# A change to a kernel

A Trainium2 kernel in raw Bass. Each change is traced through the code before it is run; then its result is given, and at the end why.

## The inputs

The reference program's inputs, by name, type and shape:

~~~text
x: float32 [64, 64, 256]
ctx_512: float32 [64, 64, 64]
L0_attn_Wq: float32 [256, 2048]
L0_attn_Wk: float32 [256, 2048]
L0_attn_Wv: float32 [256, 4096]
L0_attn_Wo: float32 [4096, 256]
L0_attn_Wa: float32 [256, 16]
L0_attn_Wb: float32 [256, 16]
L0_attn_qcw: float32 [2048, 4]
L0_attn_qcb: float32 [2048]
L0_attn_kcw: float32 [2048, 4]
L0_attn_kcb: float32 [2048]
L0_attn_vcw: float32 [4096, 4]
L0_attn_vcb: float32 [4096]
L0_ffn_w1: float32 [1024, 256]
L0_ffn_b1: float32 [1024]
L0_ffn_w2: float32 [256, 1024]
L0_ffn_b2: float32 [256]
~~~

## The kernel

This version passes the check below. Parts that the changes do not touch are left out, as marked.

~~~python
from contextlib import ExitStack
import numpy as np
import concourse.bass as bass
from concourse import mybir
ALU = mybir.AluOpType
ACT = mybir.ActivationFunctionType
F32 = mybir.dt.float32
F16 = mybir.dt.float16
AX_X = mybir.AxisListType.X
ds = bass.ds
P = 128
T = 64
E = 256
NB = 64
GT = 512
G = NB * T // GT
NP = GT // P
NH = 16
DK = 128
CD = 64
F = 1024
FB = F // P
WS = 64.0
D8 = 8
BL = 32
AHEAD = 4
NHEADS = G * NH
# ... lines 28 to 33 left out
C_REP = 384
C_GM = C_REP + 256
# ... lines 36 to 50 left out
def build(nc, x, ctxT, ctxR, wall, wo, wab, cw, w1, b1, w2, b2, cst, out):
    ctx = ExitStack()
    with ctx:
        def sb(name, shape, dt=F32):
            return ctx.enter_context(nc.sbuf_tensor(name, shape, dt))
        def sem(name):
            return ctx.enter_context(nc.semaphore(name))
        WH = sb("WH", [P, 2, NH * 512], F16)
        WL = sb("WL", [P, 2, NH * 512], F16)
        WO = sb("WO", [P, 2 * NH, E])
        SCR = sb("SCR", [P, 8192])
        CST = sb("CST", [P, NCST])
        CW = sb("CW", [P, NH, 20])
        AB32 = sb("AB32", [P, 2, 32])
        ABH = sb("ABH", [P, 2, 32], F16)
        ABL = sb("ABL", [P, 2, 32], F16)
        W1 = sb("W1", [P, 2, F], F16)
        W2 = sb("W2", [P, FB, E], F16)
        B1 = sb("B1", [P, FB])
        B2 = sb("B2", [P, E])
        XP = sb("XP", [P, 2, NP, E])
        XN = sb("XN", [P, 2, NP, E])
# ... lines 73 to 82 stand in the diff
        Y = sb("Y", [P, 4, GT])
        KQ = sb("KQ", [P, 2, 2, GT])
        SQ = sb("SQ", [P, GT])
        NEG = sb("NEG", [P, NP, BL])
        U0S = sb("U0S", [P, NP, T])
        M = sb("M", [P, 2, NP, T])
        KN = sb("KN", [P, 2, BL])
# ... lines 90 to 92 left out
        RI = sb("RI", [P, BL])
        KNL = sb("KNL", [P, BL])
# ... lines 95 to 101 stand in the diff
        NBAT = G * 2
        XHD = dram("XHD", [G, P, 4, GT], F16)
        EQD = dram("EQD", [G, P, NH, 256])
        BED = dram("BED", [P, G * 64])
# ... lines 106 to 110 left out
        X1D = dram("X1D", [G, P, NP, E])
        def scr(lo, n):
            return SCR[:, lo:lo + n]
        V = XN[:, 0].rearrange("p a e -> p (a e)").rearrange("p (b t) -> p b t", t=GT)
        VW = XN[:, 1]
        ZG = XV[:, :, :].rearrange("p c t -> p (c t)").bitcast(F32).rearrange("p (n h) -> p n h", h=32)
        XKF = XK[:, :, :].rearrange("p c t -> p (c t)").bitcast(F32)
# ... lines 118 to 125 stand in the diff
        TERN = Y[:, :, :].rearrange("p b t -> p (b t)")
        GEX = Y[:, 0:2, :].rearrange("p k (n h) -> p k n h", h=NH)
        LTA = Y[:, 2, :].rearrange("p (n h) -> p n h", h=NH)
        LTM = Y[:, 3, :].rearrange("p (n h) -> p n h", h=NH)
        LP = scr(0, 1024).rearrange("p (j i) -> p j i", j=BL)
        LPD = scr(0, 1024 + BL + 1)[:, 0:BL * (BL + 1)].rearrange("p (j i) -> p j i", j=BL)[:, :, 0]
        LY = scr(1024, 1024).rearrange("p (j i) -> p j i", j=BL)
        LYD = scr(1024, 1024 + BL + 1)[:, 0:BL * (BL + 1)].rearrange("p (j i) -> p j i", j=BL)[:, :, 0]
        LT_ = scr(2048, 1024)
        PGK = [scr(3072 + 512 * i, 512) for i in range(2)]
        PGV = [scr(4096 + 512 * i, 512).rearrange("p (a k t) -> p a k t", a=NP, k=2) for i in range(2)]
        PGVF = [scr(4096 + 512 * i, 512) for i in range(2)]
        EN = [scr(5120 + 512 * i, 512).rearrange("p (l t) -> p l t", t=T) for i in range(2)]
# ... lines 139 to 152 stand in the diff
        BANK = [ctx.enter_context(nc.psum_tensor(f"PS{i}", [P, GT], F32)) for i in range(8)]
        PJ = BANK[0:4]
        CH, VWB = BANK[4], BANK[5]
        AC = BANK[6:8]
        psN = CH[:, 0:128].rearrange("p (a t) -> p a t", a=NP)
# ... lines 158 to 175 stand in the diff
        LW = [S[f"ld_w{n}"] for n in range(4)]
        def start_counts(eng, who):
            for n in owned[who].split():
                eng.sem_inc(S[n], 1)
        def at(count):
            return count + 1
# ... lines 182 to 184 left out
        def pairs(h, per=1, more=0):
# ... lines 186 to 215 left out
        def _(sp):
# ... lines 217 to 392 left out
                if ph == 2 and exists(back(k, 8)):
                    load_query_sums(back(k, 8))
# ... lines 395 to 445 stand in the diff
                for p in range(NP):
                    for n in range(2):
                        pool.wait_ge(S["dec_exp"], at(8 * g + 2 * p + n + 1))
                        eq = EQB[g % 2][:, 8 * n:8 * n + 8, p, :]
                        nc.gpsimd.tensor_tensor(eq, eq, CST[:, C_MQ:C_MQ + 64][:, None, :].broadcast_to([P, 8, T]), ALU.mult).then_inc(S["masked"], 1)
            def lanes_begin(k):
                def done(n):
                    pool.wait_ge(S["lane"], batches(k, LANE_OPS, n))
                pool.wait_ge(S["ld_lp"], batches(k, 64, 64))
                pool.wait_ge(S["ld_bl"], batches(k, 64, 64))
                pool.nop(nofuse=True)
                nc.gpsimd.tensor_scalar(KD[:, :], LPD, 1e-24, None, ALU.max).then_inc(S["lane"], 1)
# ... lines 458 to 460 left out
                nc.gpsimd.tensor_tensor(RI[:, :], KD[:, :], MHALF[:, :], ALU.pow).then_inc(S["lane"], 1)
# ... lines 462 to 465 left out
                nc.gpsimd.tensor_tensor(KNL[:, :], KD[:, :], RI[:, :], ALU.mult).then_inc(S["lane"], 1)
                done(5)
                nc.gpsimd.tensor_tensor(RI[:, :], RI[:, :], RI[:, :], ALU.mult).then_inc(S["lane"], 1)
                done(6)
                nc.gpsimd.tensor_tensor(RI[:, :], RI[:, :], BLN[:, :], ALU.mult).then_inc(S["lane"], 1)
                done(7)
                nc.gpsimd.tensor_tensor(LP, LP, RI[:, :][:, :, None].broadcast_to([P, BL, BL]), ALU.mult).then_inc(S["lane"], 1)
# ... lines 473 to 479 left out
                nc.gpsimd.tensor_tensor(LY[:, j + 1:BL, 0:m], LY[:, j + 1:BL, 0:m], t, ALU.subtract).then_inc(S["lane"], 1)
            def lanes_end(k):
                pool.wait_ge(S["lane"], batches(k, LANE_OPS, LANE_OPS - 3))
                nc.gpsimd.tensor_tensor(LY, LY, RI[:, :][:, :, None].broadcast_to([P, BL, BL]), ALU.mult).then_inc(S["lane"], 1)
                pool.wait_ge(S["ld_ql"], batches(k, 16, 16))
                pool.nop(nofuse=True)
                nc.gpsimd.tensor_scalar(QL[:, :], QL[:, :], 1e-24, None, ALU.max).then_inc(S["lane"], 1)
                pool.wait_ge(S["lane"], batches(k, LANE_OPS, LANE_OPS - 1))
                nc.gpsimd.tensor_tensor(QNL[:, :], QL[:, :], MHALF[:, :], ALU.pow).then_inc(S["lane"], 1)
            def squares(k):
                pool.wait_ge(S["silu2"], heads(k, 1, 1))
                pool.wait_ge(S["qs_mm"], heads(k))
                nc.gpsimd.tensor_tensor(SQ[:, :], KQ[:, k[1] % 2, 1, :], KQ[:, k[1] % 2, 1, :], ALU.mult).then_inc(S["sq"], 1)
            def step(v, k):
# ... lines 494 to 500 left out
                    if ph == 7:
                        lanes_end(kb)
# ... lines 503 to 521 stand in the diff
            A_ = nc.scalar
            def split(n):
                act.wait_ge(LW[n % 4], 16 * (n // 4 + 1))
                A_.activation(WH[:, n // 4, (n % 4) * 2048:(n % 4 + 1) * 2048], SCR[:, (n % 4) * 2048:(n % 4 + 1) * 2048],
                              ACT.Copy, scale=WS).then_inc(S["w_hi"], 1)
# ... lines 527 to 588 left out
            def step(v, k):
# ... lines 590 to 609 left out
                if exists(v):
                    silu_v(v, 1)
# ... lines 612 to 637 stand in the diff
            V_ = nc.vector
            dve.wait_ge(S["ld_const"], 80)
            V_.tensor_copy(ABH[:, :, :], AB32[:, :, :]).then_inc(S["conv_scaled"], 1)
            cwv = CW[:, :, :].rearrange("p h (b n) -> p (h b) n", n=5)[:, :, 0:4]
            V_.tensor_scalar(cwv, cwv, 1.0 / WS, None, ALU.mult).then_inc(S["conv_scaled"], 1)
            dve.wait_ge(S["conv_scaled"], 2)
            V_.tensor_tensor(ABL[:, :, :], AB32[:, :, :], ABH[:, :, :], ALU.subtract).then_inc(S["conv_scaled"], 1)
            V_.memset(XB[:, :, :, GT:GT + 1], 0.0).then_inc(S["conv_scaled"], 1)
# ... lines 646 to 662 stand in the diff
                    dve.wait_ge(S["xh_done"], at(2 * g + c + 1))
                    V_.tensor_tensor(XB[:, s, 2 + c, 0:GT], PJ[2 * s + c][:, :], XB[:, s, c, 0:GT], ALU.subtract).then_inc(S["xl_done"], 1)
            def gates_in(g):
                dve.wait_ge(S["gate_mm"], at(g + 1))
                V_.tensor_copy(ZG[:, NP * g:NP * g + NP, :], BANK[4 + g % 2][:, 0:128].rearrange("p (a n) -> p a n", a=NP)).then_inc(S["z_done"], 1)
            for g in range(G):
                s = g % 2
                dve.wait_ge(S[f"ld_x{s}"], at(16 * (g // 2) + 16))
                pair_stats("ln_step", 13 * g, XP[:, s])
                norm_stats("ln_step", 13 * g)
# ... lines 673 to 749 left out
                V_.tensor_tensor(M[:, v[1] % 2], psU, T1[u][:, l0:l0 + 4, :], ALU.mult).then_inc(S["m_done"], 1)
# ... lines 751 to 757 left out
            def residual(g):
                dve.wait_ge(S["out_mm"], at(g * NH + NH))
                dve.wait_ge(S["ld_xa"], at(g * 16 + 16))
                for n in range(2):
                    xv = XP[:, 0, 2 * n:2 * n + 2, :].rearrange("p a e -> p (a e)")
                    V_.tensor_tensor(xv, AC[n][:, :], xv, ALU.add).then_inc(S["xa_done"], 1)
            def step(v, k):
# ... lines 765 to 778 left out
                if exists(k):
                    for m in (1, 2, 3):
# ... lines 781 to 853 stand in the diff
            mm = nc.tensor.matmul
            pe.wait_ge(S["ld_const"], 80)
            pe.wait_ge(S["conv_scaled"], 4)
            def transposes(g):
# ... lines 858 to 861 left out
                for c in range(2):
                    for p in range(NP):
                        ins = nc.tensor.transpose(PJ[2 * s + c][:, P * p:P * p + P], XN[:, s, p, P * c:P * c + P], ident)
                    ins.then_inc(S["tr_done"], 1)
            def gates(g):
# ... lines 867 to 870 left out
                for p in range(NP):
                    for n in range(2):
                        k = 0
                        for c in range(2):
                            for xi, wt in ((c, ABH), (2 + c, ABH), (c, ABL)):
                                o = P * p + 1 - n
                                ins = mm(BANK[4 + s][:, 32 * p + 16 * n:32 * p + 16 * n + 16], XB[:, s, xi, o:o + P], wt[:, c, 16 * n:16 * n + 16],
# ... lines 878 to 885 left out
            for g in range(G):
                for p in range(NP):
                    n0 = NP * g + p
                    pe.wait_ge(S["rhq_done"], at(n0 + 1))
                    if n0 >= 2:
                        pe.wait_ge(S["dec_exp"], at(2 * n0 - 2))
                    for n in range(2):
                        mm(PJ[2 * (p % 2) + n][:, :], CST[:, C_LE:C_LE + 128], RHQ[p % 2][:, 8 * n:8 * n + 8, :].rearrange("p a t -> p (a t)"),
# ... lines 894 to 900 stand in the diff
                pe.wait_ge(S[f"conv{b}"], heads(h, 3))
                n = 0
                w0 = (h[1] % NH) * 512 + WCOL[b]
                for c in range(2):
                    for wt, xi in ((WH, c), (WH, 2 + c), (WL, c)):
                        ins = mm(PJ[b][:, :], wt[:, c, w0:w0 + P], xb[:, xi, :], start=(n == 0), stop=(n == 5))
                        n += 1
                ins.then_inc(S[f"proj{b}"], 1)
            def values(w, half):
                if half == 0:
                    pe.wait_ge(S["silu0"], heads(w, 1, 1))
                    pe.wait_ge(S["silu1"], heads(w, 1, 1))
                pe.wait_ge(S["vw_ev"], heads(w, 2, half))
                for i in range(2):
                    a = 2 * half + i
                    for n in range(2):
                        ins = mm(VWB[:, E * i:E * i + E], V[:, n, P * a:P * a + P], WO[:, 2 * (w[1] % NH) + n, :], start=(n == 0), stop=(n == 1))
# ... lines 918 to 923 left out
            def off_diagonal(v):
# ... lines 925 to 928 left out
                for a in range(NP):
                    for n in range(2):
                        r = 64 * n
                        ins = mm(psN[r + 32:r + 64, a, :], PGV[s][r:r + 32, a, 0, 32:64], EN[u][r:r + 32, l0 + a, 0:32],
# ... lines 933 to 1012 left out
            pe.wait_ge(S["conv0"], at(3 * NHEADS))
            pe.wait_ge(S["conv1"], at(3 * NHEADS))
            pe.wait_ge(S["conv2"], at(3 * NHEADS))
            pe.wait_ge(S["conv3"], at(3 * NHEADS))
# ... lines 1017 to 1097 stand in the diff
    import concourse.bacc as _bacc
# ... lines 1099 to 1101 left out
    x = a["x"].reshape(G, NP, P, E).transpose(0, 2, 1, 3)
    c = a["ctx_512"]
    ctxT = c.reshape(G, 8 * T, CD).transpose(0, 2, 1)
    ctxR = c.reshape(G, 8, T, CD).transpose(0, 2, 1, 3)
    wq = a["L0_attn_Wq"].reshape(E, NH, DK)
    wk = a["L0_attn_Wk"].reshape(E, NH, DK)
    wv = a["L0_attn_Wv"].reshape(E, NH, 2 * DK)
# ... lines 1109 to 1118 left out
    b2 = _np.broadcast_to(a["L0_ffn_b2"][None, :], (P, E))
# ... lines 1120 to 1131 left out
~~~

## The check

Each version is built for the chip and then run in the instruction-level simulator with its race detector on. The run must end, and the outputs must be finite and agree with the reference within bounds. A version can fail by a data race, a semaphore race, a deadlock, NaN or inf, wrong values, a read of memory that it has not written, or a refusal by the build. The simulator fills memory that was never written with NaN and refuses most reads of bytes that still belong to an earlier tile.

## Change 1, to the kernel above

~~~diff
--- before.py
+++ after.py
@@ -73,10 +73,10 @@
         XB = sb("XB", [P, 2, 4, GT + 1], F16)
         XV = sb("XV", [P, 4, GT], F16)
         XK = sb("XK", [P, 4, GT], F16)
-        STT6 = sb("STT6", [P, NP, 6])
-        MV = sb("MV", [P, NP, 2])
-        RSTD = sb("RSTD", [P, NP])
-        VE = sb("VE", [P, NP])
+        STT6 = sb("STT6", [P, 2, NP, 6])
+        MV = sb("MV", [P, 2, NP, 2])
+        RSTD = sb("RSTD", [P, 2, NP])
+        VE = sb("VE", [P, 2, NP])
         MHALF = sb("MHALF", [P, BL])
         PHALF = sb("PHALF", [P, BL])
         MONE = sb("MONE", [P, BL])
@@ -95,7 +95,7 @@
         QNL = sb("QNL", [P, BL])
         ONES = sb("ONES", [P, BL])
         VB = sb("VB", [P, 64, 2, 9])
-        MX = sb("MX", [P, 4, 8])
+        MX = sb("MX", [P, 2, 8])
         SMALL = sb("SMALL", [P, 8])
         def dram(name, shape, dt=F32):
             return nc.dram_tensor(name, shape, dt).ap()
@@ -118,8 +118,6 @@
         LA = XKF[:, 0:512].rearrange("p (n h) -> p n h", h=NH)
         BEA = XKF[:, 512:1024].rearrange("p (g h a) -> p g h a", g=G, a=NP)
         XVF = XV[:, :, :].rearrange("p c t -> p (c t)").bitcast(F32)
-        CT = XVF[0:CD, 0:512]
-        VT = XVF[:, 512:1024].rearrange("p (b c) -> p b c", c=CD)
         WRAW = [KQ[:, :, :, :].rearrange("p s k t -> p (s k t)"), XP[:, :, :, :].rearrange("p s a e -> p (s a e)")]
         EQB = [scr(4096 * i, 4096).rearrange("p (h a t) -> p h a t", h=NH, a=NP) for i in range(2)]
         RHQ = [V.rearrange("p a (h t) -> p (a h) t", t=T), VW.rearrange("p a (h t) -> p (a h) t", t=T)]
@@ -139,14 +137,18 @@
         T1 = [scr(6144 + 512 * i, 512).rearrange("p (l t) -> p l t", t=T) for i in range(2)]
         EQM = [scr(7168 + 256 * i, 256) for i in range(2)]
         QS = [scr(7680 + 128 * i, 128) for i in range(2)]
-        KG = scr(0, 4096).rearrange("p (c b g t) -> p c b g t", c=2, b=8, g=4)
-        ES = scr(4096, 2048).rearrange("p (c r g t) -> p c r g t", c=2, r=4, g=4)
-        PT = scr(6144, 2048).rearrange("p (r q s) -> p r q s", r=4, q=4)
-        H = scr(0, 4096).rearrange("p (f t) -> p f t", f=FB)
-        HH = scr(4096, 2048).bitcast(F16).rearrange("p (f t) -> p f t", f=FB)
-        HL = scr(6144, 2048).bitcast(F16).rearrange("p (f t) -> p f t", f=FB)
-        QT = KQ[:, 0]
-        XF = [XB[:, 0, 2 * i:2 * i + 2, 0:GT] for i in range(2)]
+        WHF, WLF = [w[:, :, :].rearrange("p c n -> p (c n)").bitcast(F32) for w in (WH, WL)]
+        WOF = WO[:, :, :].rearrange("p n e -> p (n e)")
+        KG = [f.rearrange("p (c b g t) -> p c b g t", c=2, b=8, g=4) for f in (scr(0, 4096), WLF[:, 0:4096])]
+        ES = [WLF[:, 4096 + 512 * n:4608 + 512 * n] for n in range(8)]
+        PT = [WHF[:, 512 * n:512 * n + 512].rearrange("p (q s) -> p q s", q=4) for n in range(8)]
+        HH = WHF[:, 4096:6144].bitcast(F16).rearrange("p (f t) -> p f t", f=FB)
+        HL = WHF[:, 6144:8192].bitcast(F16).rearrange("p (f t) -> p f t", f=FB)
+        H = WOF[:, 0:2048].rearrange("p (f t) -> p f t", f=4)
+        XC = [WOF[:, 2048 + 1024 * n:3072 + 1024 * n].rearrange("p (a e) -> p a e", e=E) for n in range(3)]
+        VBS = [VB, scr(4096, 1152).rearrange("p (n g d) -> p n g d", g=2, d=9)]
+        VTS = [XVF[:, 512 * n:512 * n + 512].rearrange("p (b c) -> p b c", c=CD) for n in range(2)]
+        QT = [KQ[:, n] for n in range(2)]
         RS = U0S[:, 0, 0:32]
         OB = M[:, 0].rearrange("p a t -> p (a t)").rearrange("p (n d) -> p n d", d=D8)
         ident = CST[:, C_ID:C_ID + 128]
@@ -158,18 +160,17 @@
         psU = CH[:, 128:384].rearrange("p (a t) -> p a t", a=NP)
         psQ = CH[:, 384:512]
         gram = CH[:, :].rearrange("p (a k t) -> p a k t", a=NP, k=2)
-        PT2 = BANK[0:2]
-        SCB = BANK[2:6]
+        SCB, TRB, PVB = BANK[0:2], BANK[2:4], BANK[4:6]
         names = "ld_const ld_wo ld_w0 ld_w1 ld_w2 ld_w3 ld_tern w_split w_hi tern_sum tern_all tern_done zeroed conv_scaled".split()
         owned = {
             "sync": """ld_x0 ld_x1 st_xh0 st_xh1 st_eq0 st_eq1 st_be ld_xv ld_xk ld_eq0 ld_eq1 ld_pv0 ld_pv1 ld_en0 ld_en1 ld_t0 ld_t1
-                       ld_kn0 ld_kn1 st_pg0 st_pg1 st_qs0 st_qs1 ld_lp ld_bl ld_ql st_le ld_xa st_x1 ld_y0 ld_y1 ld_ctx st_out0 st_out1""",
-            "pool": "rstd masked sq lane vb_done rstd2",
-            "act": """xh_done gate_s dec_exp tap0 tap1 tap2 tap3 silu0 silu1 silu2 silu3 vw_ev n_ev qs_ev xh2 exp_done pt_done gelu_done""",
+                       ld_kn0 ld_kn1 st_pg0 st_pg1 st_qs0 st_qs1 ld_lp ld_bl ld_ql st_le ld_xa st_x1 ld_y0 ld_y1 ld_y2 ld_kg0 ld_kg1 ld_vt0 ld_vt1 st_out0 st_out1 st_out2""",
+            "pool": "rstd masked sq lane kg_zero vb_done rstd_a rstd_b hh_done b2_done",
+            "act": """xh_done gate_s dec_exp tap0 tap1 tap2 tap3 silu0 silu1 silu2 silu3 vw_ev n_ev qs_ev qt_done xh2 exp_done pt_done gelu_done""",
             "dve": """ln_step xl_done z_done gate_v rhq_done conv0 conv1 conv2 conv3 m_done pg_done xa_done
-                      ln2 xl2 kg_done mx_done sub_done rs_done ob_done nrm_done hh_done hl_done b2_done x3_done zero_e""",
+                      ln_a ln_b xl2 mx_done sub_done rs_done ob_done nrm_done hl_done x3_done zero_e""",
             "pe": """tr_done gate_mm dec_mm proj0 proj1 proj2 proj3 vw_mm nu_mm qs_mm h_mm out_mm gr_mm
-                     tr2 rep_mm sc_mm pt_mm pv_mm f1_mm f2_mm""",
+                     tr_a tr_b sc_mm pt_mm pv_mm f1_mm f2_mm""",
         }
         names += " ".join(owned.values()).split()
         S = {n: sem(n) for n in names}
@@ -395,51 +396,60 @@
             schedule(sp, step)
             keep(G - 1)
             sp.wait_ge(S["st_x1"], at(16 * G))
-            def group(g, g2, par):
-                one = ds(g, 1)
-                sp.wait_ge(S[f"st_out{par}"], at(g2 * 16))
-                sp.nop(nofuse=True)
-                sp.dma_start(XP[:, par], X1D[one].rearrange("a p n e -> (a p) n e")).then_inc(S[f"ld_y{par}"], 16)
-                sp.wait_ge(S["kg_done"], at(g * 2))
-                sp.wait_ge(S["vb_done"], at(g * 2))
-                sp.nop(nofuse=True)
-                sp.dma_start(CT, ctxT[one].rearrange("a c t -> (a c) t")).then_inc(S["ld_ctx"], 16)
-                sp.dma_start(VT[0:64], ctxR[one].rearrange("a t b c -> (a t) b c")).then_inc(S["ld_ctx"], 16)
-                sp.dma_start(VT[64:128], ctxR[one].rearrange("a t b c -> (a t) b c")).then_inc(S["ld_ctx"], 16)
-            def result(g, par):
-                sp.wait_ge(S["x3_done"], at(g * 2 + 2))
-                sp.nop(nofuse=True)
-                sp.dma_start(out[ds(g, 1)].rearrange("a p n e -> (a p) n e"), XP[:, par]).then_inc(S[f"st_out{par}"], 16)
-            group(0, 0, 0)
-            with sp.Fori(0, G // 2 - 1) as g2:
-                group(g2 * 2 + 1, g2, 1)
-                result(g2 * 2, 0)
-                group(g2 * 2 + 2, g2 + 1, 0)
-                result(g2 * 2 + 1, 1)
-            group(G - 1, G // 2 - 1, 1)
-            result(G - 2, 0)
-            result(G - 1, 1)
-            for par in range(2):
-                sp.wait_ge(S[f"st_out{par}"], at(8 * G))
+            def keys(i):
+                s = i % 2
+                if i < 2:
+                    sp.wait_ge(S["kg_zero"], at(i + 1))
+                else:
+                    sp.wait_ge(S["sc_mm"], at(8 * (i - 1)))
+                for c in range(2):
+                    for r in range(4):
+                        for q in range(4):
+                            row = 32 * r + D8 * q
+                            kv = 4 * c + r
+                            sp.dma_start(KG[s][row:row + D8, c, :, q, :],
+                                         ctxT[i, D8 * kv:D8 * kv + D8, :].rearrange("d (b t) -> d b t", t=T)).then_inc(S[f"ld_kg{s}"], 16)
+            def attended(i):
+                s = i % 2
+                if i >= 2:
+                    sp.wait_ge(S["vb_done"], at(2 * i - 2))
+                for n in range(2):
+                    sp.dma_start(VTS[s][64 * n:64 * n + 64], ctxR[i]).then_inc(S[f"ld_vt{s}"], 16)
+            def rows(i):
+                s = i % 3
+                sp.wait_ge(S[f"st_out{s}"], at(16 * (i // 3)))
+                sp.dma_start(XC[s], X1D[i]).then_inc(S[f"ld_y{s}"], 16)
+            def result(i):
+                s = i % 3
+                sp.wait_ge(S["x3_done"], at(2 * i + 2))
+                sp.dma_start(out[i], XC[s]).then_inc(S[f"st_out{s}"], 16)
+            rows(0)
+            keys(0)
+            attended(0)
+            rows(1)
+            keys(1)
+            attended(1)
+            rows(2)
+            for i in range(G):
+                if i + 2 < G:
+                    keys(i + 2)
+                    attended(i + 2)
+                result(i)
+                if i + 3 < G:
+                    rows(i + 3)
+            for s in range(3):
+                sp.wait_ge(S[f"st_out{s}"], at(16 * ((G - s + 2) // 3)))
         @block.gpsimd
         def _(pool):
             start_counts(pool, "pool")
-            nc.gpsimd.memset(VB[:, :, :, :], 0.0).then_inc(S["zeroed"], 1)
+            nc.gpsimd.memset(MHALF[:, :], -0.5).then_inc(S["zeroed"], 1)
             pool.wait_ge(S["zeroed"], 1)
-            nc.gpsimd.memset(VB[:, :, :, 8:9], 0.0).then_inc(S["zeroed"], 1)
+            nc.gpsimd.memset(ONES[:, :], 1.0).then_inc(S["zeroed"], 1)
             pool.wait_ge(S["zeroed"], 2)
-            nc.gpsimd.memset(VB[0:64, :, 0, 8:9], 1.0).then_inc(S["zeroed"], 1)
-            pool.wait_ge(S["zeroed"], 3)
-            nc.gpsimd.memset(VB[64:128, :, 1, 8:9], 1.0).then_inc(S["zeroed"], 1)
-            pool.wait_ge(S["zeroed"], 4)
-            nc.gpsimd.memset(MHALF[:, :], -0.5).then_inc(S["zeroed"], 1)
-            pool.wait_ge(S["zeroed"], 5)
-            nc.gpsimd.memset(ONES[:, :], 1.0).then_inc(S["zeroed"], 1)
-            pool.wait_ge(S["zeroed"], 6)
             pool.wait_ge(S["ld_const"], 80)
             for g in range(G):
                 pool.wait_ge(S["ln_step"], at(g * 13 + 9))
-                nc.gpsimd.tensor_tensor(RSTD[:, :], VE[:, :], MHALF[:, 0:NP], ALU.pow).then_inc(S["rstd"], 1)
+                nc.gpsimd.tensor_tensor(RSTD[:, 0], VE[:, 0], MHALF[:, 0:NP], ALU.pow).then_inc(S["rstd"], 1)
             pool.wait_ge(S["tern_sum"], 2)
             nc.gpsimd.partition_all_reduce(SMALL[:, 2:4], SMALL[:, 0:2], P, bass.bass_isa.ReduceOp.add).then_inc(S["tern_all"], 1)
             for g in range(G):
@@ -503,19 +513,58 @@
                 if exists(back(k, 1)):
                     squares(back(k, 1))
             schedule(pool, step)
-            with pool.Fori(0, G) as g:
-                pool.wait_ge(S["ld_ctx"], at(g * 48 + 48))
-                pool.wait_ge(S["pv_mm"], at(g * 4))
-                pool.nop(nofuse=True)
+            for s in range(2):
+                pool.wait_ge(S[f"st_pg{s}"], at(16 * (NHEADS // 2)))
+            pool.wait_ge(S["st_le"], at(48 * 2 * G))
+            nc.gpsimd.memset(scr(0, 4096), 0.0).then_inc(S["kg_zero"], 1)
+            for b in range(4):
+                pool.wait_ge(S[f"proj{b}"], at(NHEADS))
+            pool.wait_ge(S["kg_zero"], at(1))
+            nc.gpsimd.memset(WLF[:, 0:4096], 0.0).then_inc(S["kg_zero"], 1)
+            pool.wait_ge(S["kg_zero"], at(2))
+            pool.wait_ge(S["nu_mm"], at(NHEADS))
+            pool.wait_ge(S["m_done"], at(NHEADS))
+            for n in range(2):
+                v = VBS[n]
+                nc.gpsimd.memset(v[:, :, :, :], 0.0).then_inc(S["zeroed"], 1)
+                pool.wait_ge(S["zeroed"], 3 + 3 * n)
+                nc.gpsimd.memset(v[0:64, :, 0, 8:9], 1.0).then_inc(S["zeroed"], 1)
+                pool.wait_ge(S["zeroed"], 4 + 3 * n)
+                nc.gpsimd.memset(v[64:128, :, 1, 8:9], 1.0).then_inc(S["zeroed"], 1)
+                pool.wait_ge(S["zeroed"], 5 + 3 * n)
+            def value_blocks(i):
+                pool.wait_ge(S[f"ld_vt{i % 2}"], at(32 * (i // 2) + 32))
+                if i >= 2:
+                    pool.wait_ge(S["pv_mm"], at(4 * i - 4))
                 for n in range(2):
-                    pool.wait_ge(S["vb_done"], at(g * 2 + n))
-                    pool.nop(nofuse=True)
-                    nc.gpsimd.tensor_copy(VB[64 * n:64 * n + 64, :, n, 0:8],
-                                          VT[64 * n:64 * n + 64, :, :].rearrange("p b (k d) -> p (b k) d", d=D8)).then_inc(S["vb_done"], 1)
-                pool.wait_ge(S["vb_done"], at(g * 2 + 2))
+                    pool.wait_ge(S["vb_done"], at(2 * i + n))
+                    nc.gpsimd.tensor_copy(VBS[i % 2][64 * n:64 * n + 64, :, n, 0:8],
+                                          VTS[i % 2][64 * n:64 * n + 64].rearrange("p b (k d) -> p (b k) d", d=D8)).then_inc(S["vb_done"], 1)
+                pool.wait_ge(S["vb_done"], at(2 * i + 2))
+            def rstd(i, side, ln, done):
+                pool.wait_ge(S[ln], at(13 * i + 9))
+                nc.gpsimd.tensor_tensor(RSTD[:, side], VE[:, side], MHALF[:, 0:NP], ALU.pow).then_inc(S[done], 1)
+            def biased(i):
+                pool.wait_ge(S["ln_b"], at(13 * i + 13))
                 for n in range(2):
-                    pool.wait_ge(S["ln2"], at(g * 26 + 13 * n + 9))
-                    nc.gpsimd.tensor_tensor(RSTD[:, :], VE[:, :], MHALF[:, 0:NP], ALU.pow).then_inc(S["rstd2"], 1)
+                    xv = XC[i % 3][:, 2 * n:2 * n + 2, :]
+                    nc.gpsimd.tensor_tensor(xv, xv, B2[:, :][:, None, :].broadcast_to([P, 2, E]), ALU.add).then_inc(S["b2_done"], 1)
+            def high_parts(i):
+                for f in range(FB):
+                    pool.wait_ge(S["gelu_done"], at(FB * i + f + 1))
+                    if f == 0:
+                        pool.wait_ge(S["f2_mm"], at(FB * i))
+                    nc.gpsimd.tensor_copy(HH[:, f, :], H[:, f % 4, :]).then_inc(S["hh_done"], 1)
+            rstd(0, 0, "ln_a", "rstd_a")
+            value_blocks(0)
+            for i in range(G + 1):
+                if i:
+                    rstd(i - 1, 1, "ln_b", "rstd_b")
+                    high_parts(i - 1)
+                    biased(i - 1)
+                if i + 1 < G:
+                    rstd(i + 1, 0, "ln_a", "rstd_a")
+                    value_blocks(i + 1)
         @block.scalar
         def _(act):
             start_counts(act, "act")
@@ -612,26 +661,47 @@
                 if exists(k):
                     tap(k, 3)
             schedule(act, step)
-            def transposed(g, n):
+            def queries(i):
                 for c in range(2):
-                    act.wait_ge(S["tr2"], at(g * 4 + 2 * n + c + 1))
-                    dst = QT[:, c, :] if n == 0 else XB[:, 0, c, 0:GT]
-                    A_.activation(dst, PT2[c][:, :], ACT.Copy).then_inc(S["xh2"], 1)
-            with act.Fori(0, G) as g:
-                transposed(g, 0)
-                for p in range(NP):
-                    pid = g * NP + p
-                    for r in range(4):
-                        act.wait_ge(S["sub_done"], at(pid * 4 + r + 1))
-                        A_.activation(ES[:, :, r], ES[:, :, r], ACT.Exp, scale=float(D8) ** -0.5).then_inc(S["exp_done"], 1)
-                    for r in range(4):
-                        act.wait_ge(S["pt_mm"], at(pid * 4 + r + 1))
-                        act.wait_ge(S["pv_mm"], at(pid))
-                        A_.activation(PT[:, r], PT2[r % 2][:, :].rearrange("p (q s) -> p q s", q=4), ACT.Copy).then_inc(S["pt_done"], 1)
-                transposed(g, 1)
+                    act.wait_ge(S["tr_a"], at(2 * i + c + 1))
+                    if i >= 2:
+                        act.wait_ge(S["sc_mm"], at(8 * i - 8))
+                    A_.activation(QT[i % 2][:, c, :], TRB[c][:, :], ACT.Copy).then_inc(S["qt_done"], 1)
+            def ffn_rows(i):
+                for c in range(2):
+                    act.wait_ge(S["tr_b"], at(2 * i + c + 1))
+                    act.wait_ge(S["f1_mm"], at(FB * i))
+                    A_.activation(XB[:, 0, c, 0:GT], TRB[c][:, :], ACT.Copy).then_inc(S["xh2"], 1)
+            def exponentials(i, u):
+                for j in range(2):
+                    n = 16 * i + 2 * u + j
+                    act.wait_ge(S["sub_done"], at(n + 1))
+                    A_.activation(ES[n % 8], ES[n % 8], ACT.Exp, scale=float(D8) ** -0.5).then_inc(S["exp_done"], 1)
+            def transposed(i, u):
+                for j in range(2):
+                    n = 16 * i + 2 * u + j
+                    act.wait_ge(S["pt_mm"], at(n + 1))
+                    act.wait_ge(S["pv_mm"], at(4 * i + u // 2 - 1))
+                    A_.activation(PT[n % 8], TRB[j][:, :].rearrange("p (q s) -> p q s", q=4), ACT.Copy).then_inc(S["pt_done"], 1)
+            def gelus(i):
                 for f in range(FB):
-                    act.wait_ge(S["f1_mm"], at(g * FB + f + 1))
-                    A_.activation(H[:, f, :], SCB[f % 4][:, :], ACT.Gelu, bias=B1[:, f:f + 1]).then_inc(S["gelu_done"], 1)
+                    act.wait_ge(S["f1_mm"], at(FB * i + f + 1))
+                    if f >= 4:
+                        act.wait_ge(S["hl_done"], at(FB * i + f - 3))
+                    A_.activation(H[:, f % 4, :], TRB[f % 2][:, :], ACT.Gelu, bias=B1[:, f:f + 1]).then_inc(S["gelu_done"], 1)
+            queries(0)
+            for i in range(G):
+                for u in range(8):
+                    if u == 3 and i:
+                        gelus(i - 1)
+                    if u == 7 and i + 1 < G:
+                        queries(i + 1)
+                    exponentials(i, u)
+                    transposed(i, u)
+                    if u == 1 and i:
+                        ffn_rows(i - 1)
+            ffn_rows(G - 1)
+            gelus(G - 1)
         @block.vector
         def _(dve):
             start_counts(dve, "dve")
@@ -646,17 +716,17 @@
             def pair_stats(done, n0, src):
                 dve.wait_ge(S[done], at(n0))
                 for p in range(NP):
-                    V_.bn_stats(STT6[:, p, :], src[:, p, :]).then_inc(S[done], 1)
+                    V_.bn_stats(STT6[:, 0, p, :], src[:, p, :]).then_inc(S[done], 1)
             def norm_stats(done, n0):
                 dve.wait_ge(S[done], at(n0 + 4))
                 dve.nop(nofuse=True)
                 for p in range(NP):
-                    V_.bn_aggr(MV[:, p, :], STT6[:, p, :]).then_inc(S[done], 1)
+                    V_.bn_aggr(MV[:, 0, p, :], STT6[:, 0, p, :]).then_inc(S[done], 1)
                 dve.wait_ge(S[done], at(n0 + 8))
-                V_.tensor_scalar(VE[:, :], MV[:, :, 1], 1e-5, None, ALU.add).then_inc(S[done], 1)
+                V_.tensor_scalar(VE[:, 0], MV[:, 0, :, 1], 1e-5, None, ALU.add).then_inc(S[done], 1)
             def norm_apply(done, src, dst):
                 for p in range(NP):
-                    V_.tensor_scalar(dst[:, p, :], src[:, p, :], MV[:, p, 0:1], RSTD[:, p:p + 1], ALU.subtract, ALU.mult).then_inc(S[done], 1)
+                    V_.tensor_scalar(dst[:, p, :], src[:, p, :], MV[:, 0, p, 0:1], RSTD[:, 0, p:p + 1], ALU.subtract, ALU.mult).then_inc(S[done], 1)
             def low_parts(g):
                 s = g % 2
                 for c in range(2):
@@ -781,73 +851,94 @@
                         conv(k, 3, m)
             schedule(dve, step)
             residual(G - 1)
-            def group(g, g2, par):
-                XC = XP[:, par]
+            def sums(i, side, ln, pairs):
+                if pairs[0] == 0:
+                    dve.wait_ge(S[ln], at(13 * i))
+                for p in pairs:
+                    V_.bn_stats(STT6[:, side, p, :], XC[i % 3][:, p, :]).then_inc(S[ln], 1)
+            def moments(i, side, ln):
+                dve.wait_ge(S[ln], at(13 * i + 4))
+                for p in range(NP):
+                    V_.bn_aggr(MV[:, side, p, :], STT6[:, side, p, :]).then_inc(S[ln], 1)
+                dve.wait_ge(S[ln], at(13 * i + 8))
+                V_.tensor_scalar(VE[:, side], MV[:, side, :, 1], 1e-5, None, ALU.add).then_inc(S[ln], 1)
+            def normalized(i, side, ln, rstd, tr):
+                dve.wait_ge(S[rstd], at(i + 1))
+                dve.wait_ge(S[tr], at(2 * i))
+                for p in range(NP):
+                    V_.tensor_scalar(XN[:, side, p, :], XC[i % 3][:, p, :], MV[:, side, p, 0:1], RSTD[:, side, p:p + 1],
+                                     ALU.subtract, ALU.mult).then_inc(S[ln], 1)
+            def shifted_scores(i, u):
+                for j in range(2):
+                    n = 16 * i + 2 * u + j
+                    dve.wait_ge(S["sc_mm"], at(8 * i + u + 1))
+                    dve.wait_ge(S["sub_done"], at(n - 1) if n >= 2 else at(0))
+                    V_.tensor_reduce(MX[:, j, :], SCB[j][:, :].rearrange("p (n t) -> p n t", t=T), AX_X, ALU.max).then_inc(S["mx_done"], 1)
+                    dve.wait_ge(S["mx_done"], at(n + 1))
+                    if n >= 8:
+                        dve.wait_ge(S["pt_mm"], at(n - 7))
+                    V_.tensor_tensor(ES[n % 8].rearrange("p (n t) -> p n t", t=T), SCB[j][:, :].rearrange("p (n t) -> p n t", t=T),
+                                     MX[:, j, :][:, :, None].broadcast_to([P, 8, T]), ALU.subtract).then_inc(S["sub_done"], 1)
+            def attended(i, p):
+                n = 4 * i + p
+                pv = PVB[p % 2][:, 0:288].rearrange("p (n d) -> p n d", d=9)
+                dve.wait_ge(S["pv_mm"], at(n + 1))
+                dve.wait_ge(S["ob_done"], at(n))
+                V_.reciprocal(RS[:, :], pv[:, :, 8]).then_inc(S["rs_done"], 1)
+                dve.wait_ge(S["rs_done"], at(n + 1))
+                dve.wait_ge(S["nrm_done"], at(n))
+                V_.tensor_tensor(OB[:, :, :], pv[:, :, 0:8], RS[:, :][:, :, None].broadcast_to([P, 32, D8]), ALU.mult).then_inc(S["ob_done"], 1)
+                dve.wait_ge(S["ob_done"], at(n + 1))
+                V_.tensor_tensor(XC[i % 3][:, p, :], XC[i % 3][:, p, :], OB[:, :, :].rearrange("p n d -> p (n d)"), ALU.add).then_inc(S["nrm_done"], 1)
+                dve.wait_ge(S["nrm_done"], at(n + 1))
+                sums(i, 1, "ln_b", (p,))
+            def low_rows(i):
                 for c in range(2):
-                    dve.wait_ge(S["rep_mm"], at(g * 2 + c + 1))
-                    for b in range(8):
-                        ins = V_.tensor_tensor(KG[:, c, b], SCB[c][:, T * b:T * b + T][:, None, :].broadcast_to([P, 4, T]),
-                                               CST[:, C_GM:C_GM + 4][:, :, None].broadcast_to([P, 4, T]), ALU.mult)
-                    ins.then_inc(S["kg_done"], 1)
-                def layer_norm(n):
-                    n0 = g * 26 + 13 * n
-                    pair_stats("ln2", n0, XC)
-                    norm_stats("ln2", n0)
-                    dve.wait_ge(S["rstd2"], at(g * 2 + n + 1))
-                    dve.wait_ge(S["tr2"], at(g * 4 + 2 * n))
-                    norm_apply("ln2", XC, XN[:, 0])
-                dve.wait_ge(S[f"ld_y{par}"], at(g2 * 16 + 16))
-                layer_norm(0)
-                def softmax_in(p):
-                    pid = g * NP + p
-                    for r, src in enumerate(SCB):
-                        sv = src[:, :].rearrange("p (c g t) -> p c g t", c=2, g=4)
-                        dve.wait_ge(S["sc_mm"], at(pid + 1))
-                        dve.wait_ge(S["sub_done"], at(pid * 4 + r))
-                        V_.tensor_reduce(MX[:, r, :], src[:, :].rearrange("p (n t) -> p n t", t=T), AX_X, ALU.max).then_inc(S["mx_done"], 1)
-                        dve.wait_ge(S["mx_done"], at(pid * 4 + r + 1))
-                        if r == 0:
-                            dve.wait_ge(S["pt_mm"], at(pid * 4))
-                        V_.tensor_tensor(ES[:, :, r], sv, MX[:, r, :].rearrange("p (c g) -> p c g", c=2)[:, :, :, None].broadcast_to([P, 2, 4, T]),
-                                         ALU.subtract).then_inc(S["sub_done"], 1)
-                def softmax_out(p):
-                    pid = g * NP + p
-                    pv = AC[p % 2][:, 0:288].rearrange("p (n d) -> p n d", d=9)
-                    dve.wait_ge(S["pv_mm"], at(pid + 1))
-                    dve.wait_ge(S["ob_done"], at(pid))
-                    V_.reciprocal(RS[:, :], pv[:, :, 8]).then_inc(S["rs_done"], 1)
-                    dve.wait_ge(S["rs_done"], at(pid + 1))
-                    dve.wait_ge(S["nrm_done"], at(pid))
-                    V_.tensor_tensor(OB[:, :, :], pv[:, :, 0:8], RS[:, :][:, :, None].broadcast_to([P, 32, D8]), ALU.mult).then_inc(S["ob_done"], 1)
-                    dve.wait_ge(S["ob_done"], at(pid + 1))
-                    V_.tensor_tensor(XC[:, p, :], XC[:, p, :], OB[:, :, :].rearrange("p n d -> p (n d)"), ALU.add).then_inc(S["nrm_done"], 1)
-                for p in range(NP):
-                    softmax_in(p)
-                    if p:
-                        softmax_out(p - 1)
-                softmax_out(NP - 1)
-                dve.wait_ge(S["nrm_done"], at(g * NP + NP))
-                layer_norm(1)
-                for c in range(2):
-                    dve.wait_ge(S["xh2"], at(g * 4 + c + 3))
-                    V_.tensor_tensor(XB[:, 0, 2 + c, 0:GT], PT2[c][:, :], XB[:, 0, c, 0:GT], ALU.subtract).then_inc(S["xl2"], 1)
-                for f in range(FB):
-                    dve.wait_ge(S["gelu_done"], at(g * FB + f + 1))
-                    V_.tensor_copy(HH[:, f, :], H[:, f, :]).then_inc(S["hh_done"], 1)
-                    dve.wait_ge(S["hh_done"], at(g * FB + f + 1))
-                    V_.tensor_tensor(HL[:, f, :], H[:, f, :], HH[:, f, :], ALU.subtract).then_inc(S["hl_done"], 1)
-                dve.wait_ge(S["ln2"], at(g * 26 + 26))
+                    dve.wait_ge(S["xh2"], at(2 * i + c + 1))
+                    dve.wait_ge(S["f1_mm"], at(FB * i))
+                    V_.tensor_tensor(XB[:, 0, 2 + c, 0:GT], TRB[c][:, :], XB[:, 0, c, 0:GT], ALU.subtract).then_inc(S["xl2"], 1)
+            def low_gelus(i, fs):
+                for f in fs:
+                    dve.wait_ge(S["hh_done"], at(FB * i + f + 1))
+                    V_.tensor_tensor(HL[:, f, :], H[:, f % 4, :], HH[:, f, :], ALU.subtract).then_inc(S["hl_done"], 1)
+            def results(i):
+                dve.wait_ge(S["f2_mm"], at(FB * i + FB))
                 for n in range(2):
-                    xv = XC[:, 2 * n:2 * n + 2, :]
-                    V_.tensor_tensor(xv, xv, B2[:, :][:, None, :].broadcast_to([P, 2, E]), ALU.add).then_inc(S["b2_done"], 1)
-                dve.wait_ge(S["f2_mm"], at(g + 1))
-                for n in range(2):
-                    xv = XC[:, 2 * n:2 * n + 2, :]
-                    dve.wait_ge(S["b2_done"], at(g * 2 + n + 1))
+                    xv = XC[i % 3][:, 2 * n:2 * n + 2, :]
+                    dve.wait_ge(S["b2_done"], at(2 * i + n + 1))
                     V_.tensor_tensor(xv, AC[n][:, :].rearrange("p (a e) -> p a e", a=2), xv, ALU.add).then_inc(S["x3_done"], 1)
-            with dve.Fori(0, G // 2) as g2:
-                for par in range(2):
-                    group(g2 * 2 + par, g2, par)
+            def arrived(i):
+                dve.wait_ge(S[f"ld_y{i % 3}"], at(16 * (i // 3) + 16))
+                sums(i, 0, "ln_a", range(NP))
+                moments(i, 0, "ln_a")
+            arrived(0)
+            normalized(0, 0, "ln_a", "rstd_a", "tr_a")
+            for i in range(G + 1):
+                live, last, following = i < G, i > 0, i + 1 < G
+                for u in range(8):
+                    if live:
+                        shifted_scores(i, u)
+                    if u == 0 and last:
+                        attended(i - 1, 3)
+                        moments(i - 1, 1, "ln_b")
+                    if u == 1 and last:
+                        normalized(i - 1, 1, "ln_b", "rstd_b", "tr_b")
+                    if u == 2 and last:
+                        low_rows(i - 1)
+                    if u in (2, 4, 6) and live:
+                        attended(i, u // 2 - 1)
+                    if u == 3 and last:
+                        low_gelus(i - 1, range(0, 3))
+                    if u == 4 and last:
+                        low_gelus(i - 1, range(3, 6))
+                    if u == 5 and following:
+                        arrived(i + 1)
+                    if u == 5 and last:
+                        low_gelus(i - 1, range(6, 8))
+                    if u == 6 and following:
+                        normalized(i + 1, 0, "ln_a", "rstd_a", "tr_a")
+                    if u == 7 and last:
+                        results(i - 1)
         @block.tensor
         def _(pe):
             start_counts(pe, "pe")
@@ -894,7 +985,7 @@
                            start=True, stop=True).then_inc(S["dec_mm"], 1)
             pe.wait_ge(S["w_split"], 8)
             pe.wait_ge(S["ld_wo"], 16)
-            pe.wait_ge(S["zeroed"], 6)
+            pe.wait_ge(S["zeroed"], 2)
             pe.wait_ge(S["dec_exp"], at(8 * G))
             def project(h, b, xb, loaded):
                 pe.wait_ge(S[loaded], groups(h, 16, 16))
@@ -1017,81 +1108,112 @@
             pe.wait_ge(S["m_done"], at(NHEADS))
             pe.wait_ge(S["xa_done"], at(2 * G))
             pe.wait_ge(S["tern_done"], 7)
-            def norm_transposes(g, n):
-                pe.wait_ge(S["ln2"], at(g * 26 + 13 * n + 13))
+            pe.wait_ge(S["vw_ev"], at(2 * NHEADS))
+            def rows_transposed(i, side, ln, done):
+                pe.wait_ge(S[ln], at(13 * i + 13))
                 for c in range(2):
                     for p in range(NP):
-                        ins = nc.tensor.transpose(PT2[c][:, P * p:P * p + P], XN[:, 0, p, P * c:P * c + P], ident)
-                    ins.then_inc(S["tr2"], 1)
-            with pe.Fori(0, G) as g:
-                pe.wait_ge(S["ld_ctx"], at(g * 48 + 48))
-                pe.wait_ge(S["gelu_done"], at(g * FB))
-                pe.wait_ge(S["hl_done"], at(g * FB))
+                        ins = nc.tensor.transpose(TRB[c][:, P * p:P * p + P], XN[:, side, p, P * c:P * c + P], ident)
+                    ins.then_inc(S[done], 1)
+            def scores(i, u):
+                p, h = u // 2, u % 2
+                pe.wait_ge(S["sub_done"], at(16 * i + 2 * u))
+                if u == 0:
+                    pe.wait_ge(S["qt_done"], at(2 * i + 2))
+                    pe.wait_ge(S[f"ld_kg{i % 2}"], at(512 * (i // 2) + 512))
                 for c in range(2):
-                    mm(SCB[c][:, :], CST[0:64, C_REP + 128 * c:C_REP + 128 * c + 128], CT, start=True, stop=True).then_inc(S["rep_mm"], 1)
-                norm_transposes(g, 0)
-                pe.wait_ge(S["xh2"], at(g * 4 + 2))
-                pe.wait_ge(S["kg_done"], at(g * 2 + 2))
-                pe.wait_ge(S["vb_done"], at(g * 2 + 2))
-                def scores(p):
-                    pid = g * NP + p
-                    if p:
-                        pe.wait_ge(S["sub_done"], at(pid * 4))
-                    for c in range(2):
-                        for n in range(2):
-                            b = 2 * p + n
-                            for r, dst in enumerate(SCB):
-                                ins = mm(dst[64 * n:64 * n + 64, 256 * c:256 * c + 256], QT[32 * r:32 * r + 32, c, T * b:T * b + T],
-                                         KG[32 * r:32 * r + 32, c, b].rearrange("p g t -> p (g t)"), start=True, stop=True, tile_position=(32 * r, 64 * n))
-                    ins.then_inc(S["sc_mm"], 1)
-                scores(0)
-                for p in range(NP):
-                    pid = g * NP + p
-                    for r in range(4):
-                        pe.wait_ge(S["exp_done"], at(pid * 4 + r + 1))
-                        if r >= 2:
-                            pe.wait_ge(S["pt_done"], at(pid * 4 + r - 1))
-                        else:
-                            pe.wait_ge(S["pt_done"], at(pid * 4))
-                        for q in range(4):
-                            ins = nc.tensor.transpose(PT2[r % 2][:, P * q:P * q + P], ES[:, q // 2, r, 2 * (q % 2):2 * (q % 2) + 2, :], ident)
-                        ins.then_inc(S["pt_mm"], 1)
-                    if p + 1 < NP:
-                        scores(p + 1)
-                    pe.wait_ge(S["pt_done"], at(pid * 4 + 4))
-                    if p >= 2:
-                        pe.wait_ge(S["nrm_done"], at(pid - 1))
-                    elif p == 0:
-                        pe.wait_ge(S["x3_done"], at(g * 2))
-                    for r in range(4):
-                        for q in range(4):
-                            kv = 4 * (q // 2) + r
-                            for n in range(2):
-                                b = 2 * p + n
-                                col = (2 * kv + q % 2) * 18
-                                ins = mm(AC[p % 2][64 * n:64 * n + 64, col:col + 18], PT[:, r, q, 64 * n:64 * n + 64],
-                                         VB[:, 8 * b + kv].rearrange("p g d -> p (g d)"), start=True, stop=True)
-                    ins.then_inc(S["pv_mm"], 1)
-                norm_transposes(g, 1)
-                pe.wait_ge(S["xl2"], at(g * 2 + 2))
-                pe.wait_ge(S["sub_done"], at(g * 16 + 16))
-                for f in range(FB):
-                    if f >= 4:
-                        pe.wait_ge(S["gelu_done"], at(g * FB + f - 3))
+                    for n in range(2):
+                        b = 2 * p + n
+                        for j in range(2):
+                            r = 2 * h + j
+                            ins = mm(SCB[j][64 * n:64 * n + 64, 256 * c:256 * c + 256], QT[i % 2][32 * r:32 * r + 32, c, T * b:T * b + T],
+                                     KG[i % 2][32 * r:32 * r + 32, c, b].rearrange("p g t -> p (g t)"), start=True, stop=True, tile_position=(32 * r, 64 * n))
+                ins.then_inc(S["sc_mm"], 1)
+            def transposes_of(i, u):
+                if u == 2 and i:
+                    pe.wait_ge(S["xl2"], at(2 * i))
+                if u == 3 and i:
+                    pe.wait_ge(S["gelu_done"], at(FB * i))
+                if u == 7 and i + 1 < G:
+                    pe.wait_ge(S["qt_done"], at(2 * i + 4))
+                for j in range(2):
+                    n = 16 * i + 2 * u + j
+                    pe.wait_ge(S["exp_done"], at(n + 1))
+                    if n >= 2:
+                        pe.wait_ge(S["pt_done"], at(n - 1))
+                    for q in range(4):
+                        ins = nc.tensor.transpose(TRB[j][:, P * q:P * q + P], ES[n % 8][:, P * q:P * q + P], ident)
+                    ins.then_inc(S["pt_mm"], 1)
+            def weighted(i, p):
+                n = 4 * i + p
+                pe.wait_ge(S["pt_done"], at(4 * n + 4))
+                if n >= 2:
+                    pe.wait_ge(S["ob_done"], at(n - 1))
+                if p == 0:
+                    pe.wait_ge(S["vb_done"], at(2 * i + 2))
+                for r in range(4):
+                    for q in range(4):
+                        kv = 4 * (q // 2) + r
+                        for b2 in range(2):
+                            col = (2 * kv + q % 2) * 18
+                            ins = mm(PVB[p % 2][64 * b2:64 * b2 + 64, col:col + 18], PT[(4 * n + r) % 8][:, q, 64 * b2:64 * b2 + 64],
+                                     VBS[i % 2][:, 8 * (2 * p + b2) + kv].rearrange("p g d -> p (g d)"), start=True, stop=True)
+                ins.then_inc(S["pv_mm"], 1)
+            def hidden(i, fs):
+                for f in fs:
+                    if f == 0:
+                        pe.wait_ge(S["xl2"], at(2 * i + 2))
+                    if f >= 2:
+                        pe.wait_ge(S["gelu_done"], at(FB * i + f - 1))
                     k = 0
                     for c in range(2):
                         for xi in (c, 2 + c):
-                            ins = mm(SCB[f % 4][:, :], W1[:, c, P * f:P * f + P], XB[:, 0, xi, 0:GT], start=(k == 0), stop=(k == 3))
+                            ins = mm(TRB[f % 2][:, :], W1[:, c, P * f:P * f + P], XB[:, 0, xi, 0:GT], start=(k == 0), stop=(k == 3))
                             k += 1
                     ins.then_inc(S["f1_mm"], 1)
-                pe.wait_ge(S["nrm_done"], at(g * NP + NP))
-                for f in range(FB):
-                    pe.wait_ge(S["hl_done"], at(g * FB + f + 1))
+            def summed(i, fs):
+                for f in fs:
+                    pe.wait_ge(S["hl_done"], at(FB * i + f + 1))
+                    if f == 0:
+                        pe.wait_ge(S["x3_done"], at(2 * i))
                     for p in range(NP):
                         for k, ht in enumerate((HH, HL)):
                             ins = mm(AC[p // 2][:, E * (p % 2):E * (p % 2) + E], ht[:, f, P * p:P * p + P], W2[:, f, :],
                                      start=(f == 0 and k == 0 and p % 2 == 0), stop=(f == FB - 1 and k == 1), skip_group_check=True)
-                ins.then_inc(S["f2_mm"], 1)
+                    ins.then_inc(S["f2_mm"], 1)
+            rows_transposed(0, 0, "ln_a", "tr_a")
+            scores(0, 0)
+            for i in range(G + 1):
+                live, last, following = i < G, i > 0, i + 1 < G
+                for u in range(8):
+                    if u == 0 and last:
+                        weighted(i - 1, 3)
+                    if u in (2, 4, 6) and live:
+                        weighted(i, u // 2 - 1)
+                    if u == 3 and last:
+                        if live:
+                            pe.wait_ge(S["pt_done"], at(16 * i + 6))
+                        hidden(i - 1, range(0, 4))
+                    if u == 7 and following:
+                        pe.wait_ge(S["pt_done"], at(16 * i + 14))
+                        rows_transposed(i + 1, 0, "ln_a", "tr_a")
+                    if u == 7 and last:
+                        summed(i - 1, range(5, 8))
+                    if u < 7 and live:
+                        scores(i, u + 1)
+                    if u == 7 and following:
+                        scores(i + 1, 0)
+                    if u == 3 and last:
+                        hidden(i - 1, range(4, 8))
+                    if live:
+                        transposes_of(i, u)
+                    if u == 1 and last:
+                        pe.wait_ge(S["pt_done"], at(16 * i + 4) if live else at(16 * i))
+                        rows_transposed(i - 1, 1, "ln_b", "tr_b")
+                    if u == 5 and last:
+                        summed(i - 1, range(0, 2))
+                    if u == 6 and last:
+                        summed(i - 1, range(2, 5))
 _NAMES = ["x", "ctxT", "ctxR", "wall", "wo", "wab", "cw", "w1", "b1", "w2", "b2", "cst"]
 def kernel(**inp):
     import numpy as _np
~~~

### Trace

1. Hunks in order.
- STT6, MV, RSTD and VE gain a side dimension, and MX becomes [P, 2, 8].
- CT and VT are dropped.
- New views: KG in SCR and WL; ES in WL; PT, HH and HL in WH; H (4 slots) and XC (3 slots) in WO; VBS, VTS, and QT in two halves of KQ.
- PSUM: SCB = banks 0-1, TRB = banks 2-3, PVB = banks 4-5, and AC stays at banks 6-7.
- Semaphores are renamed and added: ld_kg, ld_vt, kg_zero, qt_done, ln_a/ln_b, rstd_a/rstd_b, tr_a/tr_b, st_out2, ld_y2. hh_done and b2_done move to pool.
- Sync: the second phase is unrolled into keys, attended, rows and result.
- Pool: VB memsets move after the first phase, so `zeroed` ends early at 2; it gains high_parts and biased.
- ACT, DVE and PE: the second phase becomes a software pipeline over i in 0..G and u in 0..7, with the FFN of i-1 inside the attention of i.
- PE's wait on `zeroed` drops from 6 to 2, and a wait on all vw_ev is added.

2. Constants: G = 64*64/512 = 8, NP = 4, FB = 8. `at(count)` returns count + 1, and `start_counts` adds one to each owned semaphore, so at(n) means n real increments.

3. Do the new views overwrite live first-phase bytes? Sync waits `st_x1` at(16 * G) before rows(0), so the residuals of every group are stored. Each residual waits for `out_mm` of its 16 heads. Pool's zeroing of SCR[0:4096] waits for st_pg and st_le. Zeroing of WL waits for `proj{b}` at(NHEADS). VBS[1] at SCR 4096..5248 waits for nu_mm and m_done. Loads into these bytes that occur in left-out lines cannot be checked directly, but each named consumer is waited for.

4. Key load counts: 2*4*4 = 32 DMAs of 16 give 512 per group. PE waits `512 * (i // 2) + 512`, which is the full sum for that parity. keys(i) for i >= 2 waits `sc_mm` at 8*(i-1), the end of group i-2, so one parity has only one group in flight. ld_vt is 2*16 = 32, waited as `32 * (i // 2) + 32`. Both counts match. The unwritten parts of KG are zeroed before loading.

5. Group 0, prologue. DVE runs arrived(0): 4 bn_stats, 4 bn_aggr and one add give ln_a = 9. Pool's `rstd(0, 0, ...)` waits for 9. DVE normalized adds 4, reaching 13, and PE rows_transposed waits for 13. ACT queries(0) evacuates TRB into QT[0], then scores(0,0) waits qt_done = 2. No cycle here.

6. Group 0, u = 0..7. At u, PE issues scores(0,u+1) and then transposes_of(0,u). scores(0,u+1) waits sub_done at 2(u+1), which is DVE unit u. At u = 2, weighted(0,0) waits pt_done = 4, from ACT units 0 and 1. DVE attended(0,0) follows shifted_scores(0,2), whose scores PE issued at u = 1. At u = 5 DVE runs arrived(1), and at u = 6 normalized(1) waits rstd_a = 2, which pool gives in its loop trip i = 0. At u = 7, PE waits pt_done = 14 (units 0..6), transposes group 1's rows, and ACT queries(1) precedes exponentials(0,7). scores(1,0) waits sub_done = 16 and qt_done = 4. All are available, so group 0 flows.

7. Group 1, u = 0..2. PE issues weighted(0,3), and DVE attended(0,3) and moments follow it. Pool gives rstd_b and then waits in high_parts(0). At u = 1 DVE normalizes. PE waits pt_done = 20 (units 0 and 1 of group 1) and transposes into TRB, and ACT ffn_rows(0) follows transposed(1,1). At u = 2 DVE runs low_rows(0) before attended(1,0), while PE's transposes_of(1,2) waits `xl2` at(2). weighted(1,0) is already issued before that wait. Order holds.

8. Group 1, u = 3. PE waits pt_done = 22 and issues hidden(0, 0..3); then scores(1,4); then hidden(0, 4..7); then transposes_of(1,3), which begins with
`if u == 3 and i: pe.wait_ge(S["gelu_done"], at(FB * i))`, that is, 8 gelus of group 0. ACT runs gelus(0) before exponentials(1,3). Each gelu with f >= 4 waits `hl_done` at FB*0 + f - 3: 1, 2, 3, 4 for f = 4, 5, 6, 7. H has four slots, so f = 7 overwrites slot 3 and needs HL of f = 3.

9. Who gives the fourth hl_done? DVE at u = 3 runs `low_gelus(i - 1, range(0, 3))`, which gives 3. The fourth, f = 3, is in `low_gelus(i - 1, range(3, 6))` at u = 4. In the loop body that line stands after
`if u in (2, 4, 6) and live: attended(i, u // 2 - 1)`, so DVE first runs shifted_scores(1,4) and attended(1,1).

10. Can shifted_scores(1,4) pass? It needs sc_mm = 13, from scores(1,4), which PE issues between the two hidden halves. scores(1,4) waits sub_done = 24, which is DVE units 0..3 of group 1, done. It passes. Its ES slots for n = 24, 25 wait pt_mm at 17 and 18, from transposes_of(1,0), done.

11. Can attended(1,1) pass? It has n = 5 and waits `pv_mm` at(6). The sixth increment is weighted(1,1), which PE issues at u = 4. PE reaches u = 4 only after transposes_of(1,3) at u = 3, which waits for 8 gelus.

12. The ring is therefore: PE at transposes_of(1,3) waits for gelu_done 8; ACT at gelu f = 7 waits for hl_done 4; DVE at attended(1,1) waits for pv_mm 6; pv_mm 6 stands behind PE's wait. Does hidden f = 7 matter? It waits gelu_done = 6, obtainable, so PE reaches the gelu wait itself. The Trainium skill describes ScalarE and VectorE queues as strict FIFO, and TensorE's only reorder as a LDWEIGHTS pull-ahead, so none of these engines slips past its wait. Pool cannot break it: high_parts only produces hh_done, and hl_done is DVE's alone.

13. Could an initial offset lift the count? start_counts adds one to hl_done, and the wait is at(4) = 5, so four real increments are needed. Three plus one gives 4. No slack.

14. Remaining places. TRB reuse: hidden f >= 2 waits for gelu f-2, and PVB reuse waits ob_done of n-2. biased waits ln_b = 13, after normalized has read XC, and results waits b2_done. ACT writes PT into WH after exponentials that depend on scores, and PE has by then passed the vw_ev wait. New operands on GpSimd (HH from H, XC plus B2, VBS) are all SBUF, so its lack of PSUM access is respected. Nothing here fails earlier on the printed lines.

15. Weighing. No race or unwritten read was found before group 1, u = 3. The ring of step 12 does not depend on timing: it closes on every schedule at the first trip with both `last` and `live`. The forecast is that the run stops with PE, ACT and DVE waiting on one another, a deadlock.

Verdict before the run: it deadlocks (chance of passing: 3 in 100).

### Result

The version deadlocked.

~~~text
DeadlockException: Deadlock detected!
simulate(): machine quiescent with 13 timeline(s) still parked — deadlock:
  Core 0: PE waits for ACT, ACT waits for DVE, DVE waits for PE.
  The program has branches, so an instruction said to be still to come may never run.
  Core 0: PE is stuck at I-17458 (EventSemaphore, just before kernel.py:1145): gelu_done (Sem181) is 8 and must be >= 9. ACT I-6631 (Activation, kernel.py:691) would add 1, but ACT is stuck at it; 56 more instructions would add to it.
  Core 0: ACT is stuck at I-6631 (Activation, kernel.py:691): hl_done (Sem202) is 4 and must be >= 5. DVE I-9787 (TensorTensor, kernel.py:903) would add 1, but comes 6 instructions after I-9777, where DVE is stu
~~~

## Trying a fix

Steps 9 and 12 found it. PE's `gelu_done` 8 against 9 is seven real gelus; ACT's `hl_done` 4 against 5 is three real ones, the missing one from `range(3, 6)`. DVE's text is cut at I-9777. DVE must supply f = 3 before `attended(1, 1)`.

~~~diff
--- before.py
+++ after.py
@@ -929,7 +929,7 @@
                         attended(i, u // 2 - 1)
                     if u == 3 and last:
-                        low_gelus(i - 1, range(0, 3))
+                        low_gelus(i - 1, range(0, 4))
                     if u == 4 and last:
-                        low_gelus(i - 1, range(3, 6))
+                        low_gelus(i - 1, range(4, 6))
                     if u == 5 and following:
                         arrived(i + 1)
~~~

At u = 3 the fourth `hl_done` needs only gelu f = 3 and Pool's copy, and those need `hidden` f = 0 to 3, already issued by PE before `scores(1, 4)`. `sub_done` for that call precedes the new item on DVE. Gelu f = 7 then passes and PE leaves its wait. The total stays eight per group. The remaining risk is a race or wrong value later in the pipeline that the early stop hid; the printed waits show none. Chance of passing: 84 in 100.

The patched version passed the check.

The run confirms that `range(0, 4)` at u = 3 opens the ring, and the check found no second fault behind it; the patched version was not run on a chip. It cures the fault: H keeps four slots and the reuse wait stays. DVE's f = 3 part now stands ahead of `shifted_scores(i, 4)`, which gives up that order. Placing the `range(3, 6)` call before `attended` at u = 4 is another candidate, untested.

## Why change 1 failed

The rule is a cycle of semaphore waits on in-order engines. The code sets the waits, and the Trainium skill on PSUM states strict FIFO for ScalarE and VectorE; its page on hangs lists unsatisfiable waits as a cause, so a chip would hang too (not run). Before the change, `H` had eight slots and no gelu waited for `hl_done`; PE waited `hl_done` at(g * FB) before the next group.

The trace in hindsight. Steps 8 to 12 decided it and hold: the eight gelus asked of ACT, the reuse wait of f = 7, and `attended(1,1)` behind the sixth `pv_mm`. Step 13 counts the starting increment rightly.

Step 3 rests partly on left-out lines, as it says. The failing run stopped too early to settle that step or the races weighed in step 14. The patched version changes only two ranges and ran to the end with the race detector on, which supports both. The trace named no second fault, and none showed.

To carry over. When a pipeline cuts a buffer to fewer slots and adds a slot-reuse wait, check that no wait ahead of the releasing instruction on its own queue can be met only after the instruction that the new wait holds up, directly or through another engine. Here, compare the releases that the gelus need (8 gelus less 4 slots, so 4) with the parts released before that point (3).
